# A change to a kernel

A Trainium2 kernel in raw Bass. Each change is traced through the code before it is run; then its result is given, and at the end why.

## The inputs

From the reference program:

~~~python
kernel_name = 'mk_seq_postln_d1_jaxref_r4_0fdc2e'
_drawn_inputs = setup_inputs
def setup_inputs(seed: int=0):
    np.random.seed(seed)
    _w = jnp.asarray
    def _L0_attn_setup():
        import jax, jax.numpy as jnp
        import numpy as np
        LN_EPS = 1e-05
        def _phi(x):
            return jax.nn.elu(x) + 1.0
        key = jax.random.key(seed)
        ks = jax.random.split(key, 5)
        B, N, D = (4, 2048, 256)
        s = 1.0 / np.sqrt(D)
        return {'H': jax.random.normal(ks[0], (B, N, D), dtype=jnp.float32), 'W_qkv': jax.random.normal(ks[1], (3 * D, D), dtype=jnp.float32) * s, 'b_qkv': jax.random.normal(ks[2], (3 * D,), dtype=jnp.float32) * 0.01, 'W_proj': jax.random.normal(ks[3], (D, D), dtype=jnp.float32) * s, 'b_proj': jax.random.normal(ks[4], (D,), dtype=jnp.float32) * 0.01, 'gamma': jnp.ones((D,), dtype=jnp.float32), 'beta': jnp.zeros((D,), dtype=jnp.float32)}
    _L0_attn_in = _L0_attn_setup()
    def _L0_ffn_setup():
        import jax, jax.numpy as jnp
        import numpy as np
        B, S, H = (4, 512, 256)
        E = 8
        GS = 2
        NG = E // GS
        F = int(H * 4 * (2.0 / 3.0))
        key = jax.random.key(seed)
        ks = jax.random.split(key, 7)
        sc_h = 1.0 / np.sqrt(H)
        sc_f = 1.0 / np.sqrt(F)
        return {'x': jax.random.normal(ks[0], (B, S, H), dtype=jnp.float32), 'Wr': jax.random.normal(ks[1], (H, E), dtype=jnp.float32) * sc_h, 'br': jnp.zeros((E,), dtype=jnp.float32), 'W_up': jax.random.normal(ks[2], (NG, H, F), dtype=jnp.float32) * sc_h, 'b_up': jax.random.normal(ks[3], (NG, F), dtype=jnp.float32) * 0.01, 'W_down': jax.random.normal(ks[4], (E, F, H), dtype=jnp.float32) * sc_f, 'b_down': jax.random.normal(ks[5], (E, H), dtype=jnp.float32) * 0.01}
    _L0_ffn_in = _L0_ffn_setup()
    _d = {'L0_attn_H': _L0_attn_in['H'], 'L0_attn_W_qkv': _L0_attn_in['W_qkv'], 'L0_attn_b_qkv': _L0_attn_in['b_qkv'], 'L0_attn_W_proj': _L0_attn_in['W_proj'], 'L0_attn_b_proj': _L0_attn_in['b_proj'], 'L0_attn_gamma': _L0_attn_in['gamma'], 'L0_attn_beta': _L0_attn_in['beta'], 'L0_ffn_Wr': _L0_ffn_in['Wr'], 'L0_ffn_br': _L0_ffn_in['br'], 'L0_ffn_W_up': _L0_ffn_in['W_up'], 'L0_ffn_b_up': _L0_ffn_in['b_up'], 'L0_ffn_W_down': _L0_ffn_in['W_down'], 'L0_ffn_b_down': _L0_ffn_in['b_down']}
    _x0 = _d['L0_attn_H']
    _d['L0_attn_H'] = jax.random.normal(jax.random.fold_in(jax.random.key(seed), 1), (1, 4096, 256), dtype=_x0.dtype)
    del _x0
    return _d
def setup_inputs(seed=0):
    import zlib
    import numpy as np
    out = dict(_drawn_inputs(seed))
    spreads = {'L0_attn_gamma': (1.0, 0.2), 'L0_attn_beta': (0.0, 0.1), 'L0_ffn_br': (0.0, 0.1)}
    factors = {'L0_ffn_b_up': 25.214, 'L0_ffn_b_down': 8.0}
    for name, (base, spread) in spreads.items():
        noise = np.random.default_rng([zlib.crc32(name.encode()), seed]).standard_normal(out[name].shape)
        drawn = base * np.exp(spread * noise) if base else spread * noise
        out[name] = jnp.asarray(drawn.astype(out[name].dtype))
    for name, factor in factors.items():
        out[name] = (out[name] * factor).astype(out[name].dtype)
    return out
~~~

## The kernel

This version passes the check below. Parts that the changes do not touch are left out, as marked.

~~~python
from contextlib import ExitStack
import numpy as np
import concourse.bass as bass
from concourse import mybir
P = 128
ALU = mybir.AluOpType
ACT = mybir.ActivationFunctionType
AX = mybir.AxisListType
F32 = mybir.dt.float32
BF16 = mybir.dt.bfloat16
I32 = mybir.dt.int32
N = 4096
D = 256
C = D // P
HEADS = 16
HD = D // HEADS
HH = HEADS // C
TB = 4
BLK = TB * P
NT = N // P
NB = NT // TB
E = 8
GS = 2
G = E // GS
F = int(D * 4 * (2.0 / 3.0))
FT = -(-F // P)
FR = F - (FT - 1) * P
KSEL = N // E
KT = KSEL // P
EPS = 1e-5
ROW = D + E
HC = D + 2
CH = 2 * P
NCH = N // CH
BITS = 30
RB = 2
ROUNDS = BITS // RB
CAND = (1 << RB) - 1
C_ID, C_HEAD, C_SAME, C_BEFORE, C_IOTA = (P * i for i in range(5))
C_HEAD8 = 5 * P
C_FOUR = C_HEAD8 + HH
C_TILE = C_FOUR + KT
C_PART = C_TILE + NT
C_HALF = C_PART + 1
C_EPS = C_HALF + TB
C_NEG = C_EPS + TB
C_ALL = C_NEG + TB
R_BK, R_BP, R_GAMMA, R_BETA = (D * i for i in range(4))
R_BR = 4 * D
R_ALL = R_BR + E
PER = N // 2 // P
HALF = PER // TB
def constants():
    p = np.arange(P)
    c = np.zeros((P, C_ALL), np.float32)
    c[:, C_ID:C_ID + P] = np.eye(P)
    c[:, C_HEAD:C_HEAD + P] = p[:, None] // HD == p // HD
    c[:, C_SAME:C_SAME + P] = p[:, None] % E == p % E
    c[:, C_BEFORE:C_BEFORE + P] = (p[:, None] % E == p % E) & (p[:, None] < p)
    c[:, C_IOTA:C_IOTA + P] = p
    c[:, C_HEAD8:C_HEAD8 + HH] = p[:, None] // HD == np.arange(HH)
    c[:, C_FOUR:C_FOUR + KT] = np.arange(KT)
    c[:, C_TILE:C_TILE + NT] = np.arange(NT)
    c[:, C_PART] = p
    c[:, C_HALF:C_HALF + TB] = -0.5
    c[:, C_EPS:C_EPS + TB] = EPS
    c[:, C_NEG:C_NEG + TB] = -1.0
    steps = [j << (BITS - RB * (r + 1)) for r in range(ROUNDS) for j in range(1, CAND + 1)]
    return c, np.tile(np.array(steps, np.int32), (P, 1))
def build(nc, x, xt, xtq, wqkv, bq, bv, wp, rows, wr, wup, bup, wdn, cst, steps, out):
    with ExitStack() as ctx:
        def sb(name, shape, dt=F32):
            return ctx.enter_context(nc.sbuf_tensor(name, shape, dt))
        def sem(name):
            return ctx.enter_context(nc.semaphore(name))
        table = nc.dram_tensor("table", [N, ROW], F32, kind="Internal").ap()
        ysum = nc.dram_tensor("ysum", [N, D], F32, kind="Internal").ap()
        ps = ctx.enter_context(nc.psum_tensor("ps", [P, 8, 512], F32))
        cs = sb("cs", [P, C_ALL])
        stp = sb("stp", [P, ROUNDS * CAND], I32)
        rw = sb("rw", [P, R_ALL])
        wqkv_s = sb("wqkv_s", [P, C, 3 * D])
        wp_s = sb("wp_s", [P, C, D])
        wr_s = sb("wr_s", [P, C, E])
# ... lines 85 to 87 left out
        h_all = sb("h_all", [P, NT, HC])
        ht_all = sb("ht_all", [P, C, N])
# ... lines 90 to 101 left out
        den = sb("den", [P, TB, HEADS])
        rden = sb("rden", [P, TB, HEADS])
        att = sb("att", [P, TB, D])
        att_t = sb("att_t", [P, TB, C, P])
        zb = sb("zb", [P, TB, D])
        zn = sb("zn", [P, 2, D])
        st = sb("st", [P, 2, 6])
        mv = sb("mv", [P, TB, 2])
        mv2 = sb("mv2", [P, TB, 2])
        ve = sb("ve", [P, TB])
        ve2 = sb("ve2", [P, TB])
        rstd = sb("rstd", [P, TB])
        rstd2 = sb("rstd2", [P, TB])
        xx = sb("xx", [P, 2, D])
        xb = sb("xb", [P, TB, D])
        us = sb("us", [P, TB, D])
        x1 = sb("x1", [P, TB, D])
        x1t = sb("x1t", [P, TB, C, P])
        lg = sb("lg", [P, NT, E])
        mx = sb("mx", [P, NT])
        sm = sb("sm", [P, NT])
# ... lines 123 to 160 left out
        s_keyw = sem("s_keyw")
        s_wts = sem("s_wts")
        s_ring = [sem(f"s_ring{i}") for i in range(2)]
        s_h = [sem(f"s_h{i}") for i in range(2)]
        s_ht = [sem(f"s_ht{i}") for i in range(2)]
        s_ones = sem("s_ones")
        s_kmm = sem("s_kmm")
        s_kx = sem("s_kx")
# ... lines 169 to 171 left out
        s_khmm = sem("s_khmm")
# ... lines 173 to 177 left out
        s_qmm = sem("s_qmm")
        s_qact = sem("s_qact")
        s_qread = sem("s_qread")
        s_q = sem("s_q")
        s_amm = sem("s_amm")
        s_den = sem("s_den")
        s_att = sem("s_att")
        s_attin = [sem(f"s_attin{i}") for i in range(2)]
        s_attmm = sem("s_attmm")
        s_attt = sem("s_attt")
        s_zmm = sem("s_zmm")
        s_zb = sem("s_zb")
        s_st = sem("s_st")
        s_st2 = sem("s_st2")
        s_mv = sem("s_mv")
        s_ve = sem("s_ve")
        s_rs = sem("s_rs")
        s_xx = sem("s_xx")
        s_xb = sem("s_xb")
        s_zn = sem("s_zn")
        s_us = sem("s_us")
        s_mv2 = sem("s_mv2")
        s_ve2 = sem("s_ve2")
        s_rs2 = sem("s_rs2")
        s_x1 = sem("s_x1")
        s_x1out = sem("s_x1out")
        s_x1free = sem("s_x1free")
        s_x1mm = sem("s_x1mm")
        s_x1t = sem("s_x1t")
        s_lmm = sem("s_lmm")
        s_lg = sem("s_lg")
        s_soft = sem("s_soft")
# ... lines 210 to 249 left out
        ident = cs[:, C_ID:C_ID + P]
# ... lines 251 to 255 left out
        xtq_t = xtq.rearrange("(c p) n -> p c n", p=P)
        block = ctx.enter_context(nc.Block())
        def pair_steps(eng, step):
            for j in range(4):
                step(0, j, "first")
            with eng.Fori(1, NB // 2 - 1) as i:
                for j in range(4):
                    step(i, j, "loop")
            for j in range(4):
                step(NB // 2 - 1, j, "last")
            for j in range(2):
                step(NB // 2, j, "drain")
        def tile_steps(eng, step):
            for kind, begin, end in (("attend", 0, HALF), ("begin", HALF, HALF + 1), ("both", HALF + 1, NB - 1),
                                     ("attended", NB - 1, NB), ("rows", NB, NB + HALF - 1),
                                     ("last", NB + HALF - 1, NB + HALF), ("drain", NB + HALF, NB + HALF + 1)):
                if end - begin == 1:
                    for t in range(TB):
                        step(begin, t, kind)
                else:
                    with eng.Fori(begin, end) as n:
                        for t in range(TB):
                            step(n, t, kind)
        def attends(kind):
            return kind in ("attend", "begin", "both", "attended")
        def prefetches(kind):
            return kind in ("attend", "begin", "both")
        def has_row(kind, t, lag):
            return {"attend": False, "begin": t >= lag, "drain": t < lag}.get(kind, True)
        def stand(eng, semaphore, value):
            eng.wait_ge(semaphore, value)
            eng.sem_inc(s_stood, 1)
        def has(kind, t, lag):
            return {"first": t >= lag, "drain": t < lag}.get(kind, True)
        @block.sync
        def _(sp):
            sp.dma_start(wqkv_s[:, :, D:2 * D], wqkv.rearrange("(c p) e -> p c e", p=P)[:, :, D:2 * D]).then_inc(s_keyw, 16)
            sp.dma_start(rw[:], rows).then_inc(s_keyw, 16)
            def load_block(i, half):
                b = 2 * i + half
                cols = bass.ds(b * BLK, BLK)
                sp.dma_start(ht_ring[:, half], xt_t[:, :, cols]).then_inc(s_ring[half], 16)
                sp.dma_start(h_all[:, bass.ds(b * TB, TB), 0:D], x_t[:, bass.ds(b * TB, TB), :]).then_inc(s_h[half], 16)
            load_block(0, 0)
            load_block(0, 1)
            sp.dma_start(cs[:], cst).then_inc(s_wts, 16)
            sp.dma_start(stp[:], steps).then_inc(s_wts, 16)
            for half in (0, 1):
                sp.dma_start(wqkv_s[:, :, 2 * D * half:2 * D * half + D],
                             wqkv.rearrange("(c p) e -> p c e", p=P)[:, :, 2 * D * half:2 * D * half + D]).then_inc(s_wts, 16)
            sp.dma_start(wp_s[:], wp.rearrange("(c p) e -> p c e", p=P)).then_inc(s_wts, 16)
            sp.dma_start(wr_s[:], wr.rearrange("(c p) e -> p c e", p=P)).then_inc(s_wts, 16)
            sp.dma_start(bq_s[:], bq).then_inc(s_wts, 16)
            sp.dma_start(bv_s[:], bv).then_inc(s_wts, 16)
            sp.dma_start(bup_s[:], bup).then_inc(s_wts, 16)
            with sp.Fori(1, NB // 2) as i:
                for half in range(2):
                    stand(sp, s_kmm, 4 * i + (2 * half - 2))
                    stand(sp, s_h[half], 16 * i)
                    load_block(i, half)
            with sp.Fori(0, NB // 2) as i:
                for half in range(2):
                    cols = bass.ds((2 * i + half) * BLK, BLK)
                    sp.dma_start(ht_all[:, :, cols], xtq_t[:, :, cols]).then_inc(s_ht[half], 16)
                    stand(sp, s_ht[half], 16 * i + 16)
            def load_up(g):
                sp.dma_start(wup_s[:], wup[bass.ds(g, 1)].rearrange("g (c p) f -> p (g c) f", p=P)).then_inc(s_wup, 16)
            def load_down(e):
                full = (FT - 1) * P
                sp.dma_start(wdn_s[:, 0:FT - 1, :],
                             wdn[bass.ds(e, 1), 0:full, :].rearrange("g (f p) d -> p (g f) d", p=P)).then_inc(s_wdn, 16)
                sp.dma_start(wdn_s[0:FR + 1, FT - 1:FT, :],
                             wdn[bass.ds(e, 1), full:F + 1, :].rearrange("g p d -> p g d")).then_inc(s_wdn, 16)
            load_up(0)
            load_down(0)
            def store_tile(n, t):
                stand(sp, s_x1, TB * n + (t + 1))
                tile = TB * n + t
                sp.dma_start(table_t[:, bass.ds(tile, 1), 0:D], x1[:, t:t + 1, :]).then_inc(s_x1out, 16)
                sp.dma_start(ysum_t[:, bass.ds(tile, 1), :], x1[:, t:t + 1, :]).then_inc(s_x1out, 16)
                stand(sp, s_x1out, 32 * TB * n + 32 * (t + 1))
                sp.sem_inc(s_x1free, 1)
# ... lines 338 to 367 left out
        def _(pe):
            def keys(i, j, kind):
# ... lines 370 to 380 left out
                if has(kind, j, 2):
                    back = j - 2
                    pe.wait_ge(s_key, 4 * i + (back + 1))
                    if j % 2 == 0:
                        if j == 0:
                            pe.wait_ge(s_h[1], 16 * i)
                        else:
                            pe.wait_ge(s_h[0], 16 * i + 16)
                    for u in range(2):
                        for c in range(C):
                            begins = kind == "first" and back == 0 and u == 0
                            ends_ = kind == "drain" and j == 1 and u == 1
                            mm = pe.matmul(ps[:, 2 + c, 0:HC], key[:, back % 4, u, c * P:(c + 1) * P],
                                           h_all[:, bass.ds(i * 8 + (2 * back + u), 1), :].rearrange("p a h -> p (a h)"),
                                           start=begins, stop=ends_, skip_group_check=True)
                    mm.then_inc(s_khmm, 1)
            pe.wait_ge(s_keyw, 32)
            pe.wait_ge(s_ones, 1)
            pair_steps(pe, keys)
            pe.wait_ge(s_wts, 16 * 9)
            pe.wait_ge(s_kh, 2)
            for c in range(C):
                for h in range(C):
                    pe.transpose(ps[:, 4, h * D + c * P:h * D + (c + 1) * P], kh[:, c, h * P:(h + 1) * P], ident)
# ... lines 405 to 412 left out
                              start=(h == 0), stop=False)
                mm = pe.matmul(ps[:, 6, half], k1row[:, half], bv_s[:, half], start=False, stop=True)
            mm.then_inc(s_kvmm, 1)
            pe.wait_ge(s_ht[0], 16 * (NB // 2))
            pe.wait_ge(s_ht[1], 16 * (NB // 2))
            def queries(n, m):
                for c in range(C):
                    mm = pe.matmul(ps[:, m, :], wqkv_s[:, c, m * P:(m + 1) * P], ht_all[:, c, bass.ds(n * BLK, BLK)],
                                   start=(c == 0), stop=(c == C - 1))
                mm.then_inc(s_qmm, 1)
            def tokens(n, t, kind):
                row = TB * (n - HALF) + t
                if attends(kind):
                    if t == 0:
                        pe.wait_ge(s_q, C * n + C)
                    pe.wait_ge(s_att, TB * n + (t + 1))
                    for c in range(C):
                        mm = pe.matmul(ps[:, 2 + t % 2, c * (P + HH):(c + 1) * (P + HH)], qt[:, c, t * P:(t + 1) * P],
                                       kvk[:, c, :], start=True, stop=True)
                    mm.then_inc(s_amm, 1)
                if has_row(kind, t, 1):
                    pe.wait_ge(s_attt, row)
                    pe.wait_ge(s_zb, row)
                    for c in range(C):
                        mm = pe.matmul(ps[:, 5 + (t - 1) % 2, 0:D], att_t[:, (t - 1) % TB, c, :], wp_s[:, c, :],
                                       start=(c == 0), stop=(c == C - 1))
                    mm.then_inc(s_zmm, 1)
                if has_row(kind, t, 4):
                    pe.wait_ge(s_x1t, row - 3)
                    for c in range(C):
                        mm = pe.matmul(ps[:, 7, D:D + E], x1t[:, t, c, :], wr_s[:, c, :], start=(c == 0), stop=(c == C - 1))
                    mm.then_inc(s_lmm, 1)
                if prefetches(kind) and t < C:
                    pe.wait_ge(s_qread, C * n + (t + 1))
                    queries(n + 1, t)
                if has_row(kind, t, 0):
                    pe.wait_ge(s_attin[t % 2], 32 * (n - HALF) + 16 * (t // 2 + 1))
                    for c in range(C):
                        mm = pe.transpose(ps[:, 4, c * P:(c + 1) * P], att[:, t, c * P:(c + 1) * P], ident)
                    mm.then_inc(s_attmm, 1)
                if has_row(kind, t, 3):
                    pe.wait_ge(s_x1, row - 2)
                    if has_row(kind, t, 4):
                        pe.wait_ge(s_lg, row - 3)
                    for c in range(C):
                        mm = pe.transpose(ps[:, 7, c * P:(c + 1) * P], x1[:, (t - 3) % TB, c * P:(c + 1) * P], ident)
                    mm.then_inc(s_x1mm, 1)
            for m in range(C):
                queries(0, m)
            pe.wait_ge(s_kv, 1)
            tile_steps(pe, tokens)
            pe.wait_ge(s_prob, 1)
            for h in range(2):
                mm = pe.transpose(ps[:, 0, h * P:(h + 1) * P], prob[:, h * NCH:(h + 1) * NCH, :].rearrange("p i e -> p (i e)"), ident)
            mm.then_inc(s_svmm, 1)
            with pe.Fori(0, ROUNDS) as r:
                pe.wait_ge(s_cnt, r + 1)
                pe.matmul(ps[:, 1, 0:CAND], cs[:, C_SAME:C_SAME + P], cnt[:], start=True, stop=True).then_inc(s_tot, 1)
            pe.wait_ge(s_sel, 1)
            pe.matmul(ps[:, 1, 0:1], cs[:, C_SAME:C_SAME + P], ends[:, 0:1], start=True, stop=True)
            pe.matmul(ps[:, 1, 1:2], cs[:, C_BEFORE:C_BEFORE + P], scan[:, CH - 1:CH], start=True, stop=True).then_inc(s_tot, 1)
            pe.wait_ge(s_sel, 2)
            pe.matmul(ps[:, 1, 0:1], cs[:, C_BEFORE:C_BEFORE + P], place[:, CH - 1:CH], start=True, stop=True).then_inc(s_tot, 1)
# ... lines 476 to 479 left out
            def lists(e):
                pe.wait_ge(s_hot, e + 1)
                for s in range(NT):
                    mm = pe.matmul(ps[:, 6, 0:2 * KT], hot[:, s, :], pay[:, s].rearrange("p w k -> p (w k)"),
                                   start=(s == 0), stop=(s == NT - 1))
                mm.then_inc(s_idmm, 1)
            def turn(e):
                pe.wait_ge(s_gat, 16 * KT * e + 16 * KT)
                for c in range(C):
                    for k in range(KT):
                        mm = pe.transpose(ps[:, 2 + c, k * P:(k + 1) * P], xg[:, k, c * P:(c + 1) * P], ident)
                mm.then_inc(s_xtmm, 1)
# ... lines 492 to 526 left out
        def _(dve):
            dve.memset(h_all[:, :, D:HC], 1.0).then_inc(s_ones, 1)
            dve.sem_inc(s_kx, 2)
            def keys(i, j, kind):
                if has(kind, j, 0):
# ... lines 532 to 534 left out
                    dve.tensor_tensor(kx[:, j % 2, :].rearrange("p (u d) -> p u d", u=2),
                                      ps[:, j % 2, :].rearrange("p (u d) -> p u d", u=2),
                                      rw[:, R_BK:R_BK + D].unsqueeze(1).to_broadcast([P, 2, D]), ALU.add).then_inc(s_kx, 1)
                if has(kind, j, 1):
                    dve.wait_ge(s_kexp, 4 * i + j)
                    b = (j - 1) % 2
                    dve.scalar_tensor_tensor(out=key[:, (j - 1) % 4].rearrange("p u d -> p (u d)"), in0=kx[:, b, :], scalar=0.0,
                                             in1=kexp[:, b, :], op0=ALU.max, op1=ALU.add).then_inc(s_key, 1)
            dve.wait_ge(s_keyw, 32)
            pair_steps(dve, keys)
            dve.wait_ge(s_khmm, NT // 2)
            for c in range(C):
                dve.tensor_copy(kh[:, c, :], ps[:, 2 + c, 0:HC]).then_inc(s_kh, 1)
# ... lines 548 to 554 left out
            dve.wait_ge(s_kvmm, 1)
            dve.tensor_tensor(kvk[:, :, 0:P], ps[:, 6, 0:D].rearrange("p (c v) -> p c v", c=C),
                              cs[:, C_HEAD:C_HEAD + P].unsqueeze(1).to_broadcast([P, C, P]), ALU.mult).then_inc(s_kv, 1)
            def make_q(n):
                for m in range(C):
                    dve.wait_ge(s_qread, C * n + (m + 1))
                    dve.scalar_tensor_tensor(out=qt[:, m, :], in0=qexp[:, m, :], scalar=1.0, in1=qrel[:, m, :],
                                             op0=ALU.min, op1=ALU.add).then_inc(s_q, 1)
            def tokens(n, t, kind):
                tile = TB * (n - HALF) + t
                if has_row(kind, t, 2):
                    u = (t - 2) % TB
                    dve.wait_ge(s_rs, tile - 1)
                    dve.tensor_scalar(zn[:, 0, :], zb[:, u, :], mv[:, u, 0:1], rstd[:, u:u + 1],
                                      ALU.subtract, ALU.mult).then_inc(s_zn, 1)
                    dve.wait_ge(s_zn, 2 * tile - 3)
                    dve.tensor_tensor(zn[:, 1, :], zn[:, 0, :], rw[:, R_GAMMA:R_GAMMA + D], ALU.mult).then_inc(s_zn, 1)
                    dve.wait_ge(s_zn, 2 * tile - 2)
                    dve.wait_ge(s_xb, tile - 1)
                    dve.tensor_tensor(us[:, u, :], zn[:, 1, :], xb[:, u, :], ALU.add).then_inc(s_us, 1)
                    dve.wait_ge(s_us, tile - 1)
                    dve.bn_stats(st[:, 1, :], us[:, u, :]).then_inc(s_st2, 1)
                if attends(kind):
                    dve.wait_ge(s_amm, TB * n + (t + 1))
                    bank = ps[:, 2 + t % 2, 0:C * (P + HH)].rearrange("p (c w) -> p c w", c=C)
                    dve.tensor_scalar(den[:, t].rearrange("p (c h) -> p c h", c=C), bank[:, :, P:P + HH], 1e-6, None,
                                      ALU.max).then_inc(s_den, 1)
                    dve.wait_ge(s_den, 2 * TB * n + (2 * t + 1))
                    dve.reciprocal(rden[:, t, :], den[:, t, :]).then_inc(s_den, 1)
                if has_row(kind, t, 2):
                    stand(dve, s_st2, tile - 1)
                    dve.bn_aggr(mv2[:, (t - 2) % TB, :], st[:, 1, :]).then_inc(s_mv2, 1)
                if attends(kind):
                    w = 0 if kind == "attend" else 1
                    j = bass.ds(TB * (n - HALF * w) + t, 1)
                    dve.wait_ge(s_den, 2 * TB * n + (2 * t + 2))
                    dve.tensor_tensor(heads[:, PER * w:PER * (w + 1), :].rearrange("p (c h) (j d) -> p c h j d", c=C, j=PER)[:, :, :, j, :].rearrange("p c h j d -> p c h (j d)"),
                                      bank[:, :, 0:P].rearrange("p c (h d) -> p c h d", h=HH),
                                      rden[:, t, :].rearrange("p (c h) -> p c h", c=C).unsqueeze(3).to_broadcast([P, C, HH, HD]),
                                      ALU.mult).then_inc(s_att, 1)
                if prefetches(kind) and t == TB - 1:
                    make_q(n + 1)
                if has_row(kind, t, 3):
                    u = (t - 3) % TB
                    dve.wait_ge(s_rs2, tile - 2)
                    dve.wait_ge(s_x1free, tile - 2)
                    dve.tensor_scalar(x1[:, u, :], us[:, u, :], mv2[:, u, 0:1], rstd2[:, u:u + 1],
                                      ALU.subtract, ALU.mult).then_inc(s_x1, 1)
                if has_row(kind, t, 4):
                    dve.wait_ge(s_lmm, tile - 3)
                    dve.tensor_tensor(lg[:, bass.ds(tile - 4, 1), :].rearrange("p a e -> p (a e)"), ps[:, 7, D:D + E],
                                      rw[:, R_BR:R_BR + E], ALU.add).then_inc(s_lg, 1)
                if has_row(kind, t, 1):
                    u = (t - 1) % TB
                    dve.wait_ge(s_zmm, tile)
                    dve.tensor_tensor(zb[:, u, :], ps[:, 5 + u % 2, 0:D], rw[:, R_BP:R_BP + D], ALU.add).then_inc(s_zb, 1)
                    dve.wait_ge(s_zb, tile + 2)
                    dve.bn_stats(st[:, 0, :], zb[:, u, :]).then_inc(s_st, 1)
                    stand(dve, s_st, tile)
                    dve.bn_aggr(mv[:, u, :], st[:, 0, :]).then_inc(s_mv, 1)
            dve.sem_inc(s_att, 2)
            dve.sem_inc(s_zb, 2)
            make_q(0)
            tile_steps(dve, tokens)
            wide = [P, NT, E]
            dve.wait_ge(s_lg, NT)
            dve.tensor_reduce(mx[:], lg[:], AX.X, ALU.max).then_inc(s_soft, 1)
            dve.wait_ge(s_soft, 1)
            dve.tensor_tensor(prob[:], lg[:], mx[:].unsqueeze(2).to_broadcast(wide), ALU.subtract).then_inc(s_soft, 1)
            dve.wait_ge(s_exp, 1)
            dve.tensor_reduce(sm[:], lg[:], AX.X, ALU.add).then_inc(s_soft, 1)
            dve.wait_ge(s_soft, 3)
            dve.reciprocal(mx[:], sm[:]).then_inc(s_soft, 1)
            dve.wait_ge(s_soft, 4)
            dve.tensor_tensor(prob[:], lg[:], mx[:].unsqueeze(2).to_broadcast(wide), ALU.mult).then_inc(s_prob, 1)
            dve.memset(thr[:], 0.0).then_inc(s_thr, 1)
            dve.memset(mid[0:64, FT - 1, :], 1.0).then_inc(s_midone, 1)
# ... lines 632 to 689 left out
            def numbers(e, k):
                dve.wait_ge(s_idmm, e + 1)
                dve.tensor_copy(idp[:], ps[:, 6, 0:2 * KT]).then_inc(s_idp, 1)
                dve.wait_ge(s_idp, e + 1)
                dve.scalar_tensor_tensor(out=idx[:, k, :], in0=idp[:, 0:KT], scalar=float(P), in1=idp[:, KT:2 * KT],
                                         op0=ALU.mult, op1=ALU.add).then_inc(s_idx, 1)
            def gates(e, k):
                dve.wait_ge(s_gat, 16 * KT * e + 16 * KT)
                dve.tensor_copy(gate[:, k, :].unsqueeze(2), xg[:, :, bass.ds(D + e, 1)]).then_inc(s_gate, 1)
# ... lines 699 to 720 left out
            def last_norm(i, half):
                b = 2 * i + half
                dve.wait_ge(s_yin[half], 16 * i + 16)
                dve.wait_ge(s_fnm, 2 * b + 2)
                for t in range(TB):
                    dve.bn_stats(fst[:, t % 2, :], h_all[:, bass.ds(b * TB + t, 1), 0:D].rearrange("p a d -> p (a d)")).then_inc(s_fst, 1)
                    stand(dve, s_fst, TB * b + (t + 1))
                    dve.bn_aggr(fmv[:, half, t, :], fst[:, t % 2, :]).then_inc(s_fmv, 1)
# ... lines 729 to 732 left out
        def _(act):
            def keys(i, j, kind):
# ... lines 735 to 740 left out
                act.wait_ge(s_kneg, 4 * i + (j + 1))
                act.activation(kexp[:, j % 2, :], kneg[:, j % 2, :], ACT.Exp, scale=-1.0).then_inc(s_kexp, 1)
            pair_steps(act, keys)
            def queries(n, m):
                act.wait_ge(s_qmm, C * n + (m + 1))
                act.activation(qrel[:, m, :], ps[:, m, :], ACT.Relu, bias=bq_s[:, m:m + 1])
                act.activation(qexp[:, m, :], ps[:, m, :], ACT.Exp, bias=bq_s[:, m:m + 1]).then_inc(s_qread, 1)
            def regroup(row, t):
                act.dma_start(att[:, t % TB:t % TB + 1, :], heads[:, bass.ds(row, 1), :]).then_inc(s_attin[t % 2], 16)
            def tokens(n, t, kind):
                tile = TB * (n - HALF) + t
                if prefetches(kind) and t < C:
                    act.wait_ge(s_q, C * n + (t + 1))
                    queries(n + 1, t)
                if kind == "begin" and t == 0:
                    act.wait_ge(s_att, PER + 2)
                    for row in range(2):
                        regroup(row, row)
                if has_row(kind, t, 0):
                    act.wait_ge(s_attmm, tile + 1)
                    act.copy(att_t[:, t].rearrange("p c k -> p (c k)"), ps[:, 4, 0:D]).then_inc(s_attt, 1)
                if has_row(kind, t, 3):
                    act.wait_ge(s_x1mm, tile - 2)
                    act.copy(x1t[:, (t - 3) % TB].rearrange("p c k -> p (c k)"), ps[:, 7, 0:D]).then_inc(s_x1t, 1)
                if has_row(kind, t, 0) and not (kind == "last" and t >= TB - 2):
                    if kind == "attended" and t == TB - 2:
                        act.wait_ge(s_att, NT + 2)
                    regroup(tile + 2, t + 2)
            act.wait_ge(s_wts, 16 * 9)
            for m in range(C):
                queries(0, m)
            tile_steps(act, tokens)
            act.wait_ge(s_soft, 2)
            act.activation(lg[:], prob[:], ACT.Exp).then_inc(s_exp, 1)
            def turn(e):
                act.wait_ge(s_xtmm, e + 1)
                for c in range(C):
                    act.copy(xgt[:, c, :], ps[:, 2 + c, :]).then_inc(s_xt, 1)
            def expert(g, k, last):
                e = GS * g + k
                for f in range(FT):
# ... lines 782 to 794 left out
            def last_norm(i, half):
                b = 2 * i + half
                stand(act, s_fnm, 2 * b + 6)
                for t in range(TB):
                    row = h_all[:, bass.ds(b * TB + t, 1), 0:D].rearrange("p a d -> p (a d)")
                    act.activation(row, row, ACT.Identity, bias=fnm[:, half, t:t + 1], scale=frs[:, half, t:t + 1]).then_inc(s_fin, 1)
# ... lines 801 to 805 left out
        def _(pool):
            def tokens(n, t, kind):
                tile = TB * (n - HALF) + t
                if has_row(kind, t, 2):
                    u = (t - 2) % TB
                    pool.wait_ge(s_mv2, tile - 1)
                    pool.tensor_tensor(ve2[:, u:u + 1], mv2[:, u, 1:2], cs[:, C_EPS:C_EPS + 1], ALU.add).then_inc(s_ve2, 1)
                    pool.wait_ge(s_ve2, tile - 1)
                    pool.tensor_tensor(rstd2[:, u:u + 1], ve2[:, u:u + 1], cs[:, C_HALF:C_HALF + 1], ALU.pow).then_inc(s_rs2, 1)
                if has_row(kind, t, 1):
                    u = (t - 1) % TB
                    row = h_all[:, bass.ds(tile - 1, 1), 0:D].rearrange("p a d -> p (a d)")
                    pool.tensor_tensor(xx[:, u % 2, :], row, row, ALU.add).then_inc(s_xx, 1)
                    pool.wait_ge(s_xx, tile)
                    pool.tensor_tensor(xb[:, u, :], xx[:, u % 2, :], rw[:, R_BETA:R_BETA + D], ALU.add).then_inc(s_xb, 1)
                    pool.wait_ge(s_mv, tile)
                    pool.tensor_tensor(ve[:, u:u + 1], mv[:, u, 1:2], cs[:, C_EPS:C_EPS + 1], ALU.add).then_inc(s_ve, 1)
                    pool.wait_ge(s_ve, tile)
                    pool.tensor_tensor(rstd[:, u:u + 1], ve[:, u:u + 1], cs[:, C_HALF:C_HALF + 1], ALU.pow).then_inc(s_rs, 1)
            pool.wait_ge(s_keyw, 32)
            pool.wait_ge(s_wts, 16 * 9)
            for half in range(2):
                pool.wait_ge(s_h[half], 16 * (NB // 2))
            tile_steps(pool, tokens)
            pool.wait_ge(s_x1out, 32 * NT)
            pool.wait_ge(s_probout, 16)
            def gather(e, k, slot_used):
                if slot_used:
                    pool.wait_ge(s_xtmm, e)
                    pool.wait_ge(s_gate, e)
                stand(pool, s_idx, e + 1)
                for j in range(KT):
                    pool.indirect_dma_start(out=xg[:, j, :], out_offset=None, in_=table[:, :],
                                            in_offset=bass.IndirectOffsetOnAxis(ap=idx[:, k, j:j + 1], axis=0)).then_inc(s_gat, 16)
# ... lines 840 to 871 left out
def kernel(L0_attn_H, L0_attn_W_qkv, L0_attn_b_qkv, L0_attn_W_proj, L0_attn_b_proj, L0_attn_gamma, L0_attn_beta,
# ... lines 873 to 901 left out
    for name, a in ins.items():
        a = np.ascontiguousarray(a)
        arrays[name] = a
        args.append(nc.dram_tensor(name, a.shape, mybir.dt.from_np(a.dtype), kind="ExternalInput").ap())
    args.append(nc.dram_tensor("out", (N, D), F32, kind="ExternalOutput").ap())
# ... lines 907 to 910 left out
~~~

## The check

Each version is built for the chip and then run in the instruction-level simulator with its race detector on. The run must end, and the outputs must be finite and agree with the reference within bounds. A version can fail by a data race, a semaphore race, a deadlock, NaN or inf, wrong values, a read of memory that it has not written, or a refusal by the build. The simulator fills memory that was never written with NaN and refuses most reads of bytes that still belong to an earlier tile. The race detector takes semaphore waits and drains, with what follows from them, as order. Queue order serves between TensorE's matmuls and transposes, except in the row-tile case below; on another engine it does not order a compute instruction's write after an earlier compute instruction's read, whatever the distance. It also counts as data races, when nothing orders them, two engines on one PSUM bank and 32-partition quadrant, reads included; two matmuls from different row tiles of one tiling mode into one bank and quadrant; and two Pool instructions in which different Q7 cores both read or both write the same 16 partitions, the cores being counted from each operand's start partition. A wait on an engine's compute instruction covers its earlier compute instructions. Most reads of SBUF or PSUM bytes last written under another tensor's name are refused, padding included.

## Change 1, to the kernel above

~~~diff
--- before.py
+++ after.py
@@ -44,11 +44,13 @@
 C_HALF = C_PART + 1
 C_EPS = C_HALF + TB
 C_NEG = C_EPS + TB
-C_ALL = C_NEG + TB
+C_PICK = C_NEG + TB
+C_ALL = C_PICK + P
 R_BK, R_BP, R_GAMMA, R_BETA = (D * i for i in range(4))
 R_BR = 4 * D
 R_ALL = R_BR + E
 PER = N // 2 // P
+PARTS = 3
 HALF = PER // TB
 def constants():
     p = np.arange(P)
@@ -65,6 +67,7 @@
     c[:, C_HALF:C_HALF + TB] = -0.5
     c[:, C_EPS:C_EPS + TB] = EPS
     c[:, C_NEG:C_NEG + TB] = -1.0
+    c[:, C_PICK:C_PICK + P] = ((p % 32 == 0) & (p // 32 < PARTS))[:, None]
     steps = [j << (BITS - RB * (r + 1)) for r in range(ROUNDS) for j in range(1, CAND + 1)]
     return c, np.tile(np.array(steps, np.int32), (P, 1))
 def build(nc, x, xt, xtq, wqkv, bq, bv, wp, rows, wr, wup, bup, wdn, cst, steps, out):
@@ -102,21 +105,22 @@
         den = sb("den", [P, TB, HEADS])
         rden = sb("rden", [P, TB, HEADS])
         att = sb("att", [P, TB, D])
-        att_t = sb("att_t", [P, TB, C, P])
-        zb = sb("zb", [P, TB, D])
-        zn = sb("zn", [P, 2, D])
+        turned = sb("turned", [P, TB, 2 * C, P])
+        zg = sb("zg", [P, TB, D])
         st = sb("st", [P, 2, 6])
         mv = sb("mv", [P, TB, 2])
         mv2 = sb("mv2", [P, TB, 2])
         ve = sb("ve", [P, TB])
         ve2 = sb("ve2", [P, TB])
+        nm = sb("nm", [P, TB])
         rstd = sb("rstd", [P, TB])
         rstd2 = sb("rstd2", [P, TB])
-        xx = sb("xx", [P, 2, D])
-        xb = sb("xb", [P, TB, D])
+        shift2 = sb("shift2", [P, TB])
         us = sb("us", [P, TB, D])
         x1 = sb("x1", [P, TB, D])
-        x1t = sb("x1t", [P, TB, C, P])
+        bp_left = sb("bp_left", [P, D])
+        bp_parts = sb("bp_parts", [PARTS * 32, D], BF16)
+        pick_parts = sb("pick_parts", [PARTS * 32, P], BF16)
         lg = sb("lg", [P, NT, E])
         mx = sb("mx", [P, NT])
         sm = sb("sm", [P, NT])
@@ -162,7 +166,8 @@
         s_wts = sem("s_wts")
         s_ring = [sem(f"s_ring{i}") for i in range(2)]
         s_h = [sem(f"s_h{i}") for i in range(2)]
-        s_ht = [sem(f"s_ht{i}") for i in range(2)]
+        s_ht = sem("s_ht")
+        s_x2b = sem("s_x2b")
         s_ones = sem("s_ones")
         s_kmm = sem("s_kmm")
         s_kx = sem("s_kx")
@@ -183,27 +188,25 @@
         s_den = sem("s_den")
         s_att = sem("s_att")
         s_attin = [sem(f"s_attin{i}") for i in range(2)]
-        s_attmm = sem("s_attmm")
-        s_attt = sem("s_attt")
+        s_parts = sem("s_parts")
+        s_turnmm = sem("s_turnmm")
+        s_turned = sem("s_turned")
         s_zmm = sem("s_zmm")
-        s_zb = sem("s_zb")
         s_st = sem("s_st")
         s_st2 = sem("s_st2")
         s_mv = sem("s_mv")
+        s_zg = sem("s_zg")
         s_ve = sem("s_ve")
         s_rs = sem("s_rs")
-        s_xx = sem("s_xx")
-        s_xb = sem("s_xb")
-        s_zn = sem("s_zn")
         s_us = sem("s_us")
         s_mv2 = sem("s_mv2")
         s_ve2 = sem("s_ve2")
+        s_nm = sem("s_nm")
         s_rs2 = sem("s_rs2")
+        s_shift2 = sem("s_shift2")
         s_x1 = sem("s_x1")
         s_x1out = sem("s_x1out")
         s_x1free = sem("s_x1free")
-        s_x1mm = sem("s_x1mm")
-        s_x1t = sem("s_x1t")
         s_lmm = sem("s_lmm")
         s_lg = sem("s_lg")
         s_soft = sem("s_soft")
@@ -308,16 +311,18 @@
             sp.dma_start(bq_s[:], bq).then_inc(s_wts, 16)
             sp.dma_start(bv_s[:], bv).then_inc(s_wts, 16)
             sp.dma_start(bup_s[:], bup).then_inc(s_wts, 16)
+            def load_queries(b):
+                cols = bass.ds(b * BLK, BLK)
+                sp.dma_start(ht_all[:, :, cols], xtq_t[:, :, cols]).then_inc(s_ht, 16)
             with sp.Fori(1, NB // 2) as i:
                 for half in range(2):
                     stand(sp, s_kmm, 4 * i + (2 * half - 2))
                     stand(sp, s_h[half], 16 * i)
                     load_block(i, half)
-            with sp.Fori(0, NB // 2) as i:
-                for half in range(2):
-                    cols = bass.ds((2 * i + half) * BLK, BLK)
-                    sp.dma_start(ht_all[:, :, cols], xtq_t[:, :, cols]).then_inc(s_ht[half], 16)
-                    stand(sp, s_ht[half], 16 * i + 16)
+            load_queries(0)
+            with sp.Fori(1, NB) as b:
+                stand(sp, s_ht, 16 * b)
+                load_queries(b)
             def load_up(g):
                 sp.dma_start(wup_s[:], wup[bass.ds(g, 1)].rearrange("g (c p) f -> p (g c) f", p=P)).then_inc(s_wup, 16)
             def load_down(e):
@@ -329,7 +334,7 @@
             load_up(0)
             load_down(0)
             def store_tile(n, t):
-                stand(sp, s_x1, TB * n + (t + 1))
+                stand(sp, s_x1, TB * n + (t + 1 + TB))
                 tile = TB * n + t
                 sp.dma_start(table_t[:, bass.ds(tile, 1), 0:D], x1[:, t:t + 1, :]).then_inc(s_x1out, 16)
                 sp.dma_start(ysum_t[:, bass.ds(tile, 1), :], x1[:, t:t + 1, :]).then_inc(s_x1out, 16)
@@ -394,10 +399,19 @@
                                            h_all[:, bass.ds(i * 8 + (2 * back + u), 1), :].rearrange("p a h -> p (a h)"),
                                            start=begins, stop=ends_, skip_group_check=True)
                     mm.then_inc(s_khmm, 1)
+            def queries(n, m):
+                for c in range(C):
+                    mm = pe.matmul(ps[:, m, :], wqkv_s[:, c, m * P:(m + 1) * P], ht_all[:, c, bass.ds(n * BLK, BLK)],
+                                   start=(c == 0), stop=(c == C - 1))
+                mm.then_inc(s_qmm, 1)
             pe.wait_ge(s_keyw, 32)
             pe.wait_ge(s_ones, 1)
             pair_steps(pe, keys)
             pe.wait_ge(s_wts, 16 * 9)
+            pe.wait_ge(s_kx, NT // 2 + 2)
+            pe.wait_ge(s_ht, 16)
+            for m in range(C):
+                queries(0, m)
             pe.wait_ge(s_kh, 2)
             for c in range(C):
                 for h in range(C):
@@ -413,15 +427,31 @@
                               start=(h == 0), stop=False)
                 mm = pe.matmul(ps[:, 6, half], k1row[:, half], bv_s[:, half], start=False, stop=True)
             mm.then_inc(s_kvmm, 1)
-            pe.wait_ge(s_ht[0], 16 * (NB // 2))
-            pe.wait_ge(s_ht[1], 16 * (NB // 2))
-            def queries(n, m):
-                for c in range(C):
-                    mm = pe.matmul(ps[:, m, :], wqkv_s[:, c, m * P:(m + 1) * P], ht_all[:, c, bass.ds(n * BLK, BLK)],
-                                   start=(c == 0), stop=(c == C - 1))
-                mm.then_inc(s_qmm, 1)
             def tokens(n, t, kind):
                 row = TB * (n - HALF) + t
+                if has_row(kind, t, 1):
+                    pe.wait_ge(s_turned, row + 1)
+                    pe.wait_ge(s_zg, row)
+                    bank = ps[:, 5 + (t - 1) % 2, 0:D]
+                    pe.matmul(bank, pick_parts[:], bp_parts[:], start=True, stop=False)
+                    for c in range(C):
+                        mm = pe.matmul(bank, turned[:, (t - 1) % TB, c, :], wp_s[:, c, :], start=False, stop=(c == C - 1))
+                    mm.then_inc(s_zmm, 1)
+                turns = 0
+                if has_row(kind, t, 0) or has_row(kind, t, 3):
+                    pe.wait_ge(s_turned, row + 1)
+                if has_row(kind, t, 0):
+                    pe.wait_ge(s_attin[t % 2], 32 * (n - HALF) + 16 * (t // 2 + 1))
+                    for c in range(C):
+                        mm = pe.transpose(ps[:, 4, c * P:(c + 1) * P], att[:, t, c * P:(c + 1) * P], ident)
+                    turns = 1
+                if has_row(kind, t, 3):
+                    pe.wait_ge(s_x1, row - 2 + TB)
+                    for c in range(C):
+                        mm = pe.transpose(ps[:, 4, D + c * P:D + (c + 1) * P], x1[:, (t - 3) % TB, c * P:(c + 1) * P], ident)
+                    turns = 1
+                if turns:
+                    mm.then_inc(s_turnmm, 1)
                 if attends(kind):
                     if t == 0:
                         pe.wait_ge(s_q, C * n + C)
@@ -430,36 +460,19 @@
                         mm = pe.matmul(ps[:, 2 + t % 2, c * (P + HH):(c + 1) * (P + HH)], qt[:, c, t * P:(t + 1) * P],
                                        kvk[:, c, :], start=True, stop=True)
                     mm.then_inc(s_amm, 1)
-                if has_row(kind, t, 1):
-                    pe.wait_ge(s_attt, row)
-                    pe.wait_ge(s_zb, row)
-                    for c in range(C):
-                        mm = pe.matmul(ps[:, 5 + (t - 1) % 2, 0:D], att_t[:, (t - 1) % TB, c, :], wp_s[:, c, :],
-                                       start=(c == 0), stop=(c == C - 1))
-                    mm.then_inc(s_zmm, 1)
-                if has_row(kind, t, 4):
-                    pe.wait_ge(s_x1t, row - 3)
-                    for c in range(C):
-                        mm = pe.matmul(ps[:, 7, D:D + E], x1t[:, t, c, :], wr_s[:, c, :], start=(c == 0), stop=(c == C - 1))
-                    mm.then_inc(s_lmm, 1)
                 if prefetches(kind) and t < C:
                     pe.wait_ge(s_qread, C * n + (t + 1))
+                    if t == 0:
+                        pe.wait_ge(s_ht, 16 * n + 32)
                     queries(n + 1, t)
-                if has_row(kind, t, 0):
-                    pe.wait_ge(s_attin[t % 2], 32 * (n - HALF) + 16 * (t // 2 + 1))
+                if has_row(kind, t, 3):
+                    pe.wait_ge(s_turned, row + 2)
                     for c in range(C):
-                        mm = pe.transpose(ps[:, 4, c * P:(c + 1) * P], att[:, t, c * P:(c + 1) * P], ident)
-                    mm.then_inc(s_attmm, 1)
-                if has_row(kind, t, 3):
-                    pe.wait_ge(s_x1, row - 2)
-                    if has_row(kind, t, 4):
-                        pe.wait_ge(s_lg, row - 3)
-                    for c in range(C):
-                        mm = pe.transpose(ps[:, 7, c * P:(c + 1) * P], x1[:, (t - 3) % TB, c * P:(c + 1) * P], ident)
-                    mm.then_inc(s_x1mm, 1)
-            for m in range(C):
-                queries(0, m)
+                        mm = pe.matmul(ps[:, 7, bass.ds((row - 3) * E, E)], turned[:, t, C + c, :], wr_s[:, c, :],
+                                       start=(c == 0), stop=(c == C - 1))
+                    mm.then_inc(s_lmm, 1)
             pe.wait_ge(s_kv, 1)
+            pe.wait_ge(s_parts, 8)
             tile_steps(pe, tokens)
             pe.wait_ge(s_prob, 1)
             for h in range(2):
@@ -540,6 +553,14 @@
                     b = (j - 1) % 2
                     dve.scalar_tensor_tensor(out=key[:, (j - 1) % 4].rearrange("p u d -> p (u d)"), in0=kx[:, b, :], scalar=0.0,
                                              in1=kexp[:, b, :], op0=ALU.max, op1=ALU.add).then_inc(s_key, 1)
+                if kind in ("loop", "last"):
+                    double(4 * i + (j - 4))
+            def double(pair):
+                dve.wait_ge(s_khmm, pair + 1)
+                tiles = h_all[:, bass.ds(2 * pair, 2), 0:D]
+                dve.scalar_tensor_tensor(out=tiles, in0=tiles, scalar=2.0,
+                                         in1=rw[:, R_BETA:R_BETA + D].unsqueeze(1).to_broadcast([P, 2, D]),
+                                         op0=ALU.mult, op1=ALU.add).then_inc(s_x2b, 1)
             dve.wait_ge(s_keyw, 32)
             pair_steps(dve, keys)
             dve.wait_ge(s_khmm, NT // 2)
@@ -555,6 +576,21 @@
             dve.wait_ge(s_kvmm, 1)
             dve.tensor_tensor(kvk[:, :, 0:P], ps[:, 6, 0:D].rearrange("p (c v) -> p c v", c=C),
                               cs[:, C_HEAD:C_HEAD + P].unsqueeze(1).to_broadcast([P, C, P]), ALU.mult).then_inc(s_kv, 1)
+            for pair in range(NT // 2 - 4, NT // 2):
+                double(pair)
+            dve.tensor_copy(pick_parts[:], cs[0:PARTS * 32, C_PICK:C_PICK + P]).then_inc(s_parts, 1)
+            dve.tensor_copy(bp_parts[:], rw[0:PARTS * 32, R_BP:R_BP + D]).then_inc(s_parts, 1)
+            done = 2
+            for part in range(1, PARTS):
+                at = slice(32 * part, 32 * part + 32)
+                src = rw[at, R_BP:R_BP + D]
+                for _ in range(part):
+                    dve.wait_ge(s_parts, done)
+                    dve.tensor_tensor(bp_left[at, :], src, bp_parts[at, :], ALU.subtract).then_inc(s_parts, 1)
+                    dve.wait_ge(s_parts, done + 1)
+                    dve.tensor_copy(bp_parts[at, :], bp_left[at, :]).then_inc(s_parts, 1)
+                    src = bp_left[at, :]
+                    done += 2
             def make_q(n):
                 for m in range(C):
                     dve.wait_ge(s_qread, C * n + (m + 1))
@@ -565,13 +601,10 @@
                 if has_row(kind, t, 2):
                     u = (t - 2) % TB
                     dve.wait_ge(s_rs, tile - 1)
-                    dve.tensor_scalar(zn[:, 0, :], zb[:, u, :], mv[:, u, 0:1], rstd[:, u:u + 1],
-                                      ALU.subtract, ALU.mult).then_inc(s_zn, 1)
-                    dve.wait_ge(s_zn, 2 * tile - 3)
-                    dve.tensor_tensor(zn[:, 1, :], zn[:, 0, :], rw[:, R_GAMMA:R_GAMMA + D], ALU.mult).then_inc(s_zn, 1)
-                    dve.wait_ge(s_zn, 2 * tile - 2)
-                    dve.wait_ge(s_xb, tile - 1)
-                    dve.tensor_tensor(us[:, u, :], zn[:, 1, :], xb[:, u, :], ALU.add).then_inc(s_us, 1)
+                    dve.wait_ge(s_x1, tile - 1)
+                    dve.scalar_tensor_tensor(out=us[:, u, :], in0=zg[:, u, :], scalar=rstd[:, u:u + 1],
+                                             in1=h_all[:, bass.ds(tile - 2, 1), 0:D].rearrange("p a d -> p (a d)"),
+                                             op0=ALU.mult, op1=ALU.add).then_inc(s_us, 1)
                     dve.wait_ge(s_us, tile - 1)
                     dve.bn_stats(st[:, 1, :], us[:, u, :]).then_inc(s_st2, 1)
                 if attends(kind):
@@ -594,30 +627,25 @@
                                       ALU.mult).then_inc(s_att, 1)
                 if prefetches(kind) and t == TB - 1:
                     make_q(n + 1)
-                if has_row(kind, t, 3):
-                    u = (t - 3) % TB
-                    dve.wait_ge(s_rs2, tile - 2)
-                    dve.wait_ge(s_x1free, tile - 2)
-                    dve.tensor_scalar(x1[:, u, :], us[:, u, :], mv2[:, u, 0:1], rstd2[:, u:u + 1],
-                                      ALU.subtract, ALU.mult).then_inc(s_x1, 1)
-                if has_row(kind, t, 4):
-                    dve.wait_ge(s_lmm, tile - 3)
-                    dve.tensor_tensor(lg[:, bass.ds(tile - 4, 1), :].rearrange("p a e -> p (a e)"), ps[:, 7, D:D + E],
-                                      rw[:, R_BR:R_BR + E], ALU.add).then_inc(s_lg, 1)
                 if has_row(kind, t, 1):
                     u = (t - 1) % TB
+                    bank = ps[:, 5 + u % 2, 0:D]
                     dve.wait_ge(s_zmm, tile)
-                    dve.tensor_tensor(zb[:, u, :], ps[:, 5 + u % 2, 0:D], rw[:, R_BP:R_BP + D], ALU.add).then_inc(s_zb, 1)
-                    dve.wait_ge(s_zb, tile + 2)
-                    dve.bn_stats(st[:, 0, :], zb[:, u, :]).then_inc(s_st, 1)
+                    dve.bn_stats(st[:, 0, :], bank).then_inc(s_st, 1)
                     stand(dve, s_st, tile)
                     dve.bn_aggr(mv[:, u, :], st[:, 0, :]).then_inc(s_mv, 1)
+                    dve.wait_ge(s_mv, tile)
+                    dve.scalar_tensor_tensor(out=zg[:, u, :], in0=bank, scalar=mv[:, u, 0:1], in1=rw[:, R_GAMMA:R_GAMMA + D],
+                                             op0=ALU.subtract, op1=ALU.mult).then_inc(s_zg, 1)
             dve.sem_inc(s_att, 2)
-            dve.sem_inc(s_zb, 2)
+            dve.sem_inc(s_zg, 2)
             make_q(0)
             tile_steps(dve, tokens)
             wide = [P, NT, E]
-            dve.wait_ge(s_lg, NT)
+            dve.wait_ge(s_lmm, NT)
+            dve.tensor_tensor(lg[:], ps[:, 7, 0:NT * E].rearrange("p (s e) -> p s e", e=E),
+                              rw[:, R_BR:R_BR + E].unsqueeze(1).to_broadcast([P, NT, E]), ALU.add).then_inc(s_lg, 1)
+            dve.wait_ge(s_lg, 1)
             dve.tensor_reduce(mx[:], lg[:], AX.X, ALU.max).then_inc(s_soft, 1)
             dve.wait_ge(s_soft, 1)
             dve.tensor_tensor(prob[:], lg[:], mx[:].unsqueeze(2).to_broadcast(wide), ALU.subtract).then_inc(s_soft, 1)
@@ -749,23 +777,30 @@
                 act.dma_start(att[:, t % TB:t % TB + 1, :], heads[:, bass.ds(row, 1), :]).then_inc(s_attin[t % 2], 16)
             def tokens(n, t, kind):
                 tile = TB * (n - HALF) + t
-                if prefetches(kind) and t < C:
-                    act.wait_ge(s_q, C * n + (t + 1))
-                    queries(n + 1, t)
                 if kind == "begin" and t == 0:
                     act.wait_ge(s_att, PER + 2)
                     for row in range(2):
                         regroup(row, row)
-                if has_row(kind, t, 0):
-                    act.wait_ge(s_attmm, tile + 1)
-                    act.copy(att_t[:, t].rearrange("p c k -> p (c k)"), ps[:, 4, 0:D]).then_inc(s_attt, 1)
-                if has_row(kind, t, 3):
-                    act.wait_ge(s_x1mm, tile - 2)
-                    act.copy(x1t[:, (t - 3) % TB].rearrange("p c k -> p (c k)"), ps[:, 7, 0:D]).then_inc(s_x1t, 1)
+                first = 0 if has_row(kind, t, 0) else C
+                last = 2 * C if has_row(kind, t, 3) else C
+                if first < last:
+                    act.wait_ge(s_turnmm, tile + 1)
+                    act.copy(turned[:, t, first:last, :].rearrange("p c k -> p (c k)"), ps[:, 4, first * P:last * P]).then_inc(s_turned, 1)
+                if prefetches(kind) and t < C:
+                    act.wait_ge(s_q, C * n + (t + 1))
+                    queries(n + 1, t)
+                if has_row(kind, t, 2):
+                    u = (t - 2) % TB
+                    act.wait_ge(s_shift2, tile - 1)
+                    act.wait_ge(s_x1free, tile - 1)
+                    act.activation(x1[:, u, :], us[:, u, :], ACT.Identity, bias=shift2[:, u:u + 1],
+                                   scale=rstd2[:, u:u + 1]).then_inc(s_x1, 1)
                 if has_row(kind, t, 0) and not (kind == "last" and t >= TB - 2):
                     if kind == "attended" and t == TB - 2:
                         act.wait_ge(s_att, NT + 2)
                     regroup(tile + 2, t + 2)
+            act.sem_inc(s_turned, 1)
+            act.sem_inc(s_x1, TB)
             act.wait_ge(s_wts, 16 * 9)
             for m in range(C):
                 queries(0, m)
@@ -810,22 +845,19 @@
                     u = (t - 2) % TB
                     pool.wait_ge(s_mv2, tile - 1)
                     pool.tensor_tensor(ve2[:, u:u + 1], mv2[:, u, 1:2], cs[:, C_EPS:C_EPS + 1], ALU.add).then_inc(s_ve2, 1)
+                    pool.tensor_tensor(nm[:, u:u + 1], mv2[:, u, 0:1], cs[:, C_NEG:C_NEG + 1], ALU.mult).then_inc(s_nm, 1)
                     pool.wait_ge(s_ve2, tile - 1)
                     pool.tensor_tensor(rstd2[:, u:u + 1], ve2[:, u:u + 1], cs[:, C_HALF:C_HALF + 1], ALU.pow).then_inc(s_rs2, 1)
+                    pool.wait_ge(s_nm, tile - 1)
+                    pool.wait_ge(s_rs2, tile - 1)
+                    pool.tensor_tensor(shift2[:, u:u + 1], nm[:, u:u + 1], rstd2[:, u:u + 1], ALU.mult).then_inc(s_shift2, 1)
                 if has_row(kind, t, 1):
                     u = (t - 1) % TB
-                    row = h_all[:, bass.ds(tile - 1, 1), 0:D].rearrange("p a d -> p (a d)")
-                    pool.tensor_tensor(xx[:, u % 2, :], row, row, ALU.add).then_inc(s_xx, 1)
-                    pool.wait_ge(s_xx, tile)
-                    pool.tensor_tensor(xb[:, u, :], xx[:, u % 2, :], rw[:, R_BETA:R_BETA + D], ALU.add).then_inc(s_xb, 1)
                     pool.wait_ge(s_mv, tile)
                     pool.tensor_tensor(ve[:, u:u + 1], mv[:, u, 1:2], cs[:, C_EPS:C_EPS + 1], ALU.add).then_inc(s_ve, 1)
                     pool.wait_ge(s_ve, tile)
                     pool.tensor_tensor(rstd[:, u:u + 1], ve[:, u:u + 1], cs[:, C_HALF:C_HALF + 1], ALU.pow).then_inc(s_rs, 1)
-            pool.wait_ge(s_keyw, 32)
             pool.wait_ge(s_wts, 16 * 9)
-            for half in range(2):
-                pool.wait_ge(s_h[half], 16 * (NB // 2))
             tile_steps(pool, tokens)
             pool.wait_ge(s_x1out, 32 * NT)
             pool.wait_ge(s_probout, 16)
~~~

### Trace

**1. The hunks, in order.**
- Constants: `C_PICK` adds 128 columns to `cs`; `PARTS = 3`.
- Buffers: `att_t`, `zb`, `zn`, `xx`, `xb`, `x1t` go. `turned`, `zg`, `nm`, `shift2`, `bp_left`, `bp_parts`, `pick_parts` come.
- Semaphores: one `s_ht`; new `s_x2b`, `s_parts`, `s_turnmm`, `s_turned`, `s_zg`, `s_nm`, `s_shift2`; `s_zb`, `s_zn`, `s_xb` and others go.
- sync: query blocks load serially; `store_tile` waits are offset by `TB`.
- PE: `queries(0, m)` moves earlier; the bias enters by a bf16 matmul; both transposes share bank 4; logits stay in bank 7.
- DVE: `double` rewrites `h_all` in place; bias splitting; `us` is built from `zg`; `bn_stats` reads PSUM.
- ACT: one copy fills `turned`; ACT writes `x1`.
- Pool: computes `shift2`; no longer reads `h_all`.

**2. Space and constants.** Removed per partition: 4096+4096+2048+2048+4096+4096 = 20480 bytes. Added: 8192+4096+16+16+1024+512+256+512 = 14624. The sum shrinks.

**3. Does `double` touch each tile once, after PE has read it?** Here `NB // 2` is 4. Loop trips i=1,2 give pairs 0 to 7, "last" (i=3) gives 8 to 11, and `range(NT // 2 - 4, NT // 2)` gives 12 to 15. `dve.wait_ge(s_khmm, pair + 1)` follows PE's read, and PE waited on `s_h` before it. At step (i,j), DVE needs the PE step of pair 4i+j-4, whose key DVE made earlier, so there is no cycle. `s_x2b` has no waiter, but `dve.wait_ge(s_parts, done)` waits on later DVE instructions and covers the doubles before `us` reads `h_all`.

**4. Bias parts.** `s_parts` runs 2, then 3,4 for part 1, then 5,6,7,8 for part 2; PE waits for 8. Every read of `bp_left` or `bp_parts` follows a wait on its writer. Operands start at partitions 32 and 64 in matching quadrants. `pick_parts` is one on rows 0, 32 and 64, so the three residual parts sum to the bias. `cs` is loaded: PE waited `s_wts` before `s_kvmm`, and DVE waited `s_kvmm`. Both matmul operands are bf16 and the output is fp32 PSUM.

**5. Early queries.** `pe.wait_ge(s_kx, NT // 2 + 2)` is 18 = 2 + 16, so DVE has read banks 0 and 1 for every key pair. ACT's key lines and part of the kv section are left out, so their use of these banks is not judged. `s_ht`: block n+1 waits 16n+32; the last, n=6, waits 128 = 8 loads. The loads are serial, so the count is unambiguous.

**6. Bank 4 and `turned`.** HALF is 4; row 0 is at n=4. PE at row r waits `s_turned` r+1, which with the initial 1 means ACT copied row r-1. ACT waits `s_turnmm` r+1. Row 0 passes on the initial increment; row 34 (drain, t=2) waits 35, met after row 33. ACT's write to slot t at row r follows PE's uses of row r-4, since `s_turnmm` r+1 covers earlier matmuls. The logits matmul waits `s_turned` row+2, which is this row's copy.

**7. Bank 7.** Each tile has its own 8 columns; 32×8 = 256. Each two-matmul group ends before the next `start`. By the Trainium skill's PSUM page, `first_mm` clears bits and leaves data alone, so finished logits survive. DVE reads after `s_lmm` reaches 32: one at begin, 28 in the middle, three at drain.

**8. Banks 5 and 6.** At row r PE waits `s_zg` r = 2+(r-2): `zg` of tile r-3, the bank's previous occupant, is finished. Row 1 uses the initial 2. DVE reads after `s_zmm`, then waits `s_st` and `s_mv` before its next uses.

**9. `x1` and `us` slots.** ACT starts `s_x1` at 4. PE at row r waits r-2+4, so x1 of tile r-3 is done. DVE waits `s_x1` tile-1 before writing `us` for tile-2: 4+(tile-5) means tile-6, the slot's last ACT reader, is done. That also shields `mv2`, since x1 of tile-6 followed `s_shift2`, hence Pool's `nm` read. `s_x1free` keeps its index-plus-one relation.

**10. `zg`: who orders DVE's write before DVE's read?** Write, at the end of step r-1: `dve.wait_ge(s_mv, tile)`, then `dve.scalar_tensor_tensor(out=zg[:, u, :], in0=bank, ...).then_inc(s_zg, 1)`, for data tile r-2. Read, at the start of step r: `dve.wait_ge(s_rs, tile - 1)`, `dve.wait_ge(s_x1, tile - 1)`, then `in0=zg[:, u, :]`.
- Trip tile=2: `zg[:, 0]` was written at tile=1. `s_rs` must reach 1. Pool raises it after `pool.wait_ge(s_mv, tile)`, and `s_mv` rises at `bn_aggr`, *before* the `zg` instruction. `s_x1` must reach 1 and already holds 4.
- Trip tile=10: slot 0 is data tile 8. `s_rs` 9 proves `bn_aggr` of tile 8. `s_x1` 9 proves x1 of tile 4. Neither proves `zg` of tile 8.
- Trip tile=33: the same relation with data tile 31.

**11. Can another route close it?** The only printed waiter on `s_zg` is PE, with value `row`; at row r that proves tile r-3, one short, and DVE takes no PE wait between the write and the read anyway. `make_q` stands before the write in the step. No drain is issued. The removed code had `dve.wait_ge(s_zb, tile + 2)` after writing `zb`, covering the next step's read; that wait left with `zb`, with no replacement on `s_zg`.

**12. Does DVE's queue order suffice?** The Trainium skill's VectorE page says the pipeline DRAIN does not make a same-engine read-after-write safe: with no semaphore between two consecutive DVE operations, a read of the tail just written came back stale. The write and read are adjacent DVE compute instructions over the same 256 columns; only sequencer waits lie between. This pair is unordered on every trip.

**13. Remaining places.** `shift2` waits on both `s_nm` and `s_rs2`; `rstd2` reaches ACT through `s_shift2`; `mv` is guarded by `s_mv`; `lg` by `s_lg`. The `x1` producer/consumer chain does not cycle: ACT writes tile r-2 at step r, and PE needs tile r-3 at row r.

**14. Forecast.** One fault was found: the `zg` write and the `us` read on DVE have nothing ordering them, from tile 2 of "begin" onward. It is present on every schedule; the other counts close. The expected first failure is a data race on `zg`.

Verdict before the run: it fails with a data race (chance of passing: 8 in 100).

### Result

The version failed with a data race.

~~~text
RaceCondition: Single-core race (core 0)
READ(zg) without proper synchronization with prior op WRITE(zg) which is DVE instruction #131, but this READ is only synchronized with DVE instructions through #130.
Prior Instruction I-2020 : DVE TensorScalarPtr wait:S[s_mv]>=1 out=[dt.float32@zg_set:[[1024, 128], [1, 256]]] in=[dt.float32@ps_set+2560:[[4096, 128], [1, 256]], dt.float32@mv_set:[[8, 128], [1, 1]], dt.float32@rw_set+512:[[1032, 128], [1, 256]]] op0=AluOpType.subtract reverse0=False op1=AluOpType.mult reverse1=False apply_transpose=False is_tensor_scalar_addr=False is_scalar_tensor_tensor=True is_tensor_tensor_scan=False negate_second_output=False  update:S[s_zg]++1
Current Instruction I-2023 : DVE TensorScalarPtr wait:S[s_x1]>=1 out=[dt.float32@us_set:[[1024, 128], [1, 256]]] in=[dt.float32@zg_set:[[1024, 128], [1, 256]], dt.float32@rstd_set:[[4, 128], [1, 1]], dt.float32@h_all_set:[[8256, 128], [1, 256]]] op0=AluOpType.mult reverse0=False op1=AluOpType.add reverse1=False apply_transpose=False is_tensor_scalar_addr=False is_scalar_tensor_tensor=True is_tensor_tensor_scan=False negate_second_output=False  update:S[s_us]++1
~~~

## Trying a fix

Steps 10 to 12 found this. DVE #131, I-2020, writes `zg` after `s_mv` and raises `s_zg`; I-2023 reads it after `s_x1>=1`, covered only through #130. A repair can wait for `s_zg` to reach `tile + 1`: the initial 2 plus `tile - 1` writes, ending with data tile `tile - 2`.

~~~diff
--- before.py
+++ after.py
@@ -602,4 +602,5 @@
                     u = (t - 2) % TB
                     dve.wait_ge(s_rs, tile - 1)
+                    dve.wait_ge(s_zg, tile + 1)
                     dve.wait_ge(s_x1, tile - 1)
                     dve.scalar_tensor_tensor(out=us[:, u, :], in0=zg[:, u, :], scalar=rstd[:, u:u + 1],
~~~

At tile 2 the wait asks for 3, reached by the write of data tile 0 one step earlier; at tile 33 it asks for 34, reached by data tile 31. The target write is always earlier on DVE, so no cycle arises. The later `s_us` wait already orders slot reuse. No space is added. The remaining risk is a fault hidden by this one, in early queries, logits in bank 7 or left-out lines. Chance of passing: 83 in 100.

The patched version passed the check.

The pass confirms that the wait on `s_zg` at `tile + 1` orders the pair, and that in the check no other fault stood behind it; the patched version was not run on a chip. The patch cures the fault. It gives up no part of the change, and the order it adds is between adjacent DVE instructions of which the second needs the first's data. The printed code shows no other place to mend.

## Why change 1 failed

The rule comes from the checker, which takes semaphore waits and drains as order, and no drain stands here: a wait covers an engine's instructions only up to the one whose completion it proves. Before the change, DVE waited on `s_zb` and `s_zn` between such writes and reads.

The skill page that step 12 names measured a pair with no semaphore between. Here two waits that do not cover the write stand between, so harm on a chip is possible but not shown; this pair on a chip: not run.

The trace in hindsight. Steps 10 to 12 decided it, and they hold: the message came at the first trip that they name, tile=2.

The pass of the patched version settles, for the checker, the bank 4, bank 7 and `x1` counts. Step 5 left ACT's unseen key lines unjudged; the check found no fault there.

To carry over. When a change replaces a buffer on one engine and drops its waits, check that the waits or drains left before the read cover the writing instruction itself, not just an earlier instruction on that engine whose completion travelled round through another engine.
